# A change to a kernel

A Trainium2 kernel in Tile for eight cores. Each change is traced through the code before it is run; then its result is given, and at the end why.

## The inputs

From the reference program:

~~~python
kernel_name = 'mk_recurrent_d1_jaxref_r4_74a9dc'
~~~

The reference program's inputs, by name, type and shape, before any split over the cores:

~~~text
L0_attn_x: bfloat16 [8, 512, 256]
L0_attn_Wq: bfloat16 [256, 256]
L0_attn_bq: bfloat16 [256]
L0_attn_Wdown: bfloat16 [256, 64]
L0_attn_bdown: bfloat16 [64]
L0_attn_Wup: bfloat16 [64, 512]
L0_attn_bup: bfloat16 [512]
L0_attn_Wout: bfloat16 [256, 256]
L0_attn_bout: bfloat16 [256]
L0_ffn_W_qkv: bfloat16 [256, 768]
L0_ffn_b_qkv: bfloat16 [768]
L0_ffn_W_gate: bfloat16 [256, 8]
L0_ffn_b_gate: bfloat16 [8]
L0_ffn_W_experts: bfloat16 [8, 256, 256]
L0_ffn_b_experts: bfloat16 [8, 256]
~~~

## The kernel

This version passes the check below.

~~~python
import ml_dtypes
import numpy as np
import concourse.bass as bass
import concourse.tile as tile
from concourse import mybir
from concourse.libnrt import (
    PhysicalAddress,
    get_dma_mask_from_physical,
    logical_to_physical_core_id,
)
_N_CORES = 8
F32 = mybir.dt.float32
BF16 = mybir.dt.bfloat16
ACTF = mybir.ActivationFunctionType
ALU = mybir.AluOpType
AX = mybir.AxisListType
ENG = mybir.EngineType
T, D, H, HD, E, DL = 512, 256, 16, 16, 8, 64
NT = T // 128
NG = 4
def input_shard_spec():
    return {"L0_attn_x": (("core_a", "core_b", "hbm"), None, None)}
def _view(t, off, dims):
    b = t[:] if not isinstance(t, bass.AP) else t
    return bass.AP(b.tensor, b.offset + off, [b.ap[0], *[list(d) for d in dims]])
def _route(arm):
    base = arm.logical - arm.logical % 8
    phys = lambda r: logical_to_physical_core_id(base + r, arm.node_id_4, trn_type="TRN2")
    dst = phys(0)
    masks = [get_dma_mask_from_physical(phys(r), dst) for r in range(8)]
    return arm.logical % 8, masks, PhysicalAddress.from_phys(dst, node_id=arm.node_id_4)
def kernel(tc: tile.TileContext, ins: dict, outs: list) -> None:
    nc = tc.nc
    ins = {k: v[tuple(slice(None) for _ in v.shape)] for k, v in ins.items()}
    x_in = ins["L0_attn_x"][0]
    out = outs[0][:, :, :]
    ident_d = nc.inline_tensor(np.eye(128, dtype=np.float32).astype(ml_dtypes.bfloat16), name="ident_c")
    ind_d = nc.inline_tensor(np.repeat(np.eye(8, dtype=np.float32), 16, axis=0).astype(ml_dtypes.bfloat16), name="ind_c")
    with (
        tc.tile_pool(name="const", bufs=1) as cp,
        tc.tile_pool(name="work", bufs=2) as wp,
        tc.tile_pool(name="pp", bufs=5) as pp,
        tc.tile_pool(name="dram", bufs=1, space=bass.MemoryType.DRAM) as dp,
    ):
        recv = cp.tile([128, 8, NT, D], BF16, name="recv")
        safe = cp.tile([1, 8, 8], F32, name="safe")
        again = cp.tile([128, 8, NT * D], BF16, name="again")
        with tc.collective(
            replica_groups=[list(range(8))], shared_outs=[recv[:], safe[:], again[:]], sems=NT + 3
        ) as cc:
            with tc.manual_schedule(engines={ENG.PE, ENG.SP}):
                _body(tc, nc, ins, x_in, out, ident_d, ind_d, cp, wp, pp, dp, recv, safe, again, cc)
def _body(tc, nc, ins, x_in, out, ident_d, ind_d, cp, wp, pp, dp, recv, safe, again, cc):
    pa = tc.tile_pool(name="pa", bufs=8, space=bass.MemoryType.PSUM)
    mp = pa.__enter__()
    x_sb = cp.tile([128, NT, D], BF16, name="x_sb")
    xv = x_in.rearrange("(t p) d -> p t d", p=128)
    nc.sync.dma_start(out=x_sb[:, 0:2, :], in_=xv[:, 0:2, :])
    nc.scalar.dma_start(out=x_sb[:, 2:4, :], in_=xv[:, 2:4, :])
    ident = cp.tile([128, 128], BF16, name="ident")
    nc.sync.dma_start(out=ident[:], in_=ident_d[:, :])
    wqkv = cp.tile([128, 2, 3 * D], BF16, name="wqkv")
    wqv = ins["L0_ffn_W_qkv"].rearrange("(k p) c -> p k c", p=128)
    nc.sync.dma_start(out=wqkv[:, 0, :], in_=wqv[:, 0, :])
    nc.scalar.dma_start(out=wqkv[:, 1, :], in_=wqv[:, 1, :])
    bqkv = cp.tile([1, 3 * D], BF16, name="bqkv")
    nc.scalar.dma_start(out=bqkv[:], in_=ins["L0_ffn_b_qkv"].unsqueeze(0))
    wg = cp.tile([128, 2, E], BF16, name="wg")
    nc.sync.dma_start(out=wg[:], in_=ins["L0_ffn_W_gate"].rearrange("(k p) c -> p k c", p=128))
    bg = cp.tile([128, E], BF16, name="bg")
    nc.sync.dma_start(out=bg[:], in_=ins["L0_ffn_b_gate"].unsqueeze(0).broadcast_to([128, E]))
    wdn = cp.tile([128, 2, DL], BF16, name="wdn")
    nc.sync.dma_start(out=wdn[:], in_=ins["L0_attn_Wdown"].rearrange("(k p) c -> p k c", p=128))
    bdn = cp.tile([1, DL], BF16, name="bdn")
    nc.sync.dma_start(out=bdn[:], in_=ins["L0_attn_bdown"].unsqueeze(0))
    wup = cp.tile([128, 2 * D], BF16, name="wup")
    nc.gpsimd.memset(wup[:], 0.0)
    nc.sync.dma_start(out=wup[0:DL, :], in_=ins["L0_attn_Wup"][:, :])
    nc.sync.dma_start(out=wup[DL:DL + 1, :], in_=ins["L0_attn_bup"].unsqueeze(0))
    wq = cp.tile([128, 2, D], BF16, name="wq")
    nc.sync.dma_start(out=wq[:], in_=ins["L0_attn_Wq"].rearrange("(k p) c -> p k c", p=128))
    bqb = cp.tile([128, D], BF16, name="bqb")
    nc.sync.dma_start(out=bqb[:], in_=ins["L0_attn_bq"].unsqueeze(0).broadcast_to([128, D]))
    we = cp.tile([128, 2, E, D], BF16, name="we")
    for k in range(2):
        nc.sync.dma_start(
            out=we[:, k, :, :],
            in_=ins["L0_ffn_W_experts"][:, k * 128:(k + 1) * 128, :].rearrange("e p f -> p e f"),
        )
    be = cp.tile([128, D], BF16, name="be")
    nc.gpsimd.memset(be[:], 0.0)
    nc.sync.dma_start(out=be[0:E, :], in_=ins["L0_ffn_b_experts"][:, :])
    nc.sync.dma_start(out=be[32:33, :], in_=ins["L0_ffn_b_qkv"][2 * D:3 * D].unsqueeze(0))
    wo = cp.tile([128, 2, D], BF16, name="wo")
    nc.sync.dma_start(out=wo[:], in_=ins["L0_attn_Wout"].rearrange("(k p) c -> p k c", p=128))
    bo = cp.tile([128, D], BF16, name="bo")
    nc.sync.dma_start(out=bo[:], in_=ins["L0_attn_bout"].unsqueeze(0).broadcast_to([128, D]))
    ones = cp.tile([1, 1], BF16, name="ones")
    nc.vector.memset(ones[:], 1.0)
    rall = cp.tile([128, 2, NT, H], F32, name="rall")
    ones_p = cp.tile([128, 1], BF16, name="ones_p")
    nc.vector.memset(ones_p[:], 1.0)
    eps = cp.tile([128, 1], F32, name="eps")
    nc.vector.memset(eps[:], 1e-5)
    kbd = [cp.tile([128, T // 16, 128], BF16, name=f"kbd{i}") for i in range(2)]
    vbd = [cp.tile([128, T // 16, 128], BF16, name=f"vbd{i}") for i in range(2)]
    warm = cp.tile([128, 512], BF16, name="warm")
    nc.vector.memset(warm[:], 0.0)
    nc.vector.memset(kbd[0][:], 0.0)
    ind = cp.tile([128, 8], BF16, name="ind")
    nc.gpsimd.dma_start(out=ind[:], in_=ind_d[:, :])
    latT = cp.tile([128, T], BF16, name="latT")
    nc.gpsimd.memset(latT[DL:128, :], 0.0)
    nc.gpsimd.memset(latT[DL:DL + 1, :], 1.0)
    vF = cp.tile([128, NT, H, HD + 1], BF16, name="vF")
    nc.gpsimd.memset(vF[:, :, :, HD:HD + 1], 1.0)
    cT = cp.tile([128, T], BF16, name="cT")
    nc.gpsimd.memset(cT[:], 0.0)
    nc.gpsimd.memset(cT[32:33, :], 1.0)
    io = cp.tile([128, E], F32, name="io")
    for e in range(E):
        nc.gpsimd.memset(io[:, e:e + 1], float(e))
    for z in (vbd[0], kbd[1], vbd[1]):
        nc.gpsimd.memset(z[:], 0.0)
    wps = mp.tile([128, 512], F32, name="wps", tag="b")
    for _ in range(10):
        nc.tensor.matmul(wps[:], lhsT=warm[:, 0:128], rhs=warm[:], start=True, stop=True)
    st = cp.tile([128, NT, 6], F32, name="st")
    mv = cp.tile([128, NT, 2], F32, name="mv")
    sd = cp.tile([128, NT], F32, name="sd")
    rstd = cp.tile([128, NT], F32, name="rstd")
    xn = cp.tile([128, NT, D], BF16, name="xn")
    xnT = cp.tile([128, 2, T], BF16, name="xnT")
    nc.scalar.activation(out=sd[:, 0:1], in_=eps[:], func=ACTF.Sqrt)
    for hf in range(2):
        h2 = slice(2 * hf, 2 * hf + 2)
        for t in (2 * hf, 2 * hf + 1):
            nc.vector.bn_stats(out=st[:, t, :], in_=x_sb[:, t, :])
            nc.vector.bn_aggr(out=mv[:, t, :], in_=st[:, t, :])
        nc.scalar.activation(out=sd[:, h2], in_=mv[:, h2, 1], func=ACTF.Sqrt, bias=eps[:, 0:1])
    edum = cp.tile([128, 1], F32, name="edum")
    nc.scalar.activation(out=edum[:], in_=sd[:, 3:4], func=ACTF.Exp, scale=0.0)
    def ln(hf):
        h2 = slice(2 * hf, 2 * hf + 2)
        nc.vector.reciprocal(out=rstd[:, h2], in_=sd[:, h2])
        pt = mp.tile([128, 2, 512], BF16, name="pt", tag="b")
        for t in (2 * hf, 2 * hf + 1):
            nc.vector.tensor_scalar(
                out=xn[:, t, :], in0=x_sb[:, t, :], scalar1=mv[:, t, 0:1], scalar2=rstd[:, t:t + 1],
                op0=ALU.subtract, op1=ALU.mult,
            )
            for k in range(2):
                nc.tensor.transpose(
                    out=pt[:, k, (t % 2) * 128:(t % 2 + 1) * 128], in_=xn[:, t, k * 128:(k + 1) * 128],
                    identity=ident[:]
                )
        nc.vector.tensor_copy(out=xnT[:, :, hf * 256:hf * 256 + 256], in_=pt[:, :, 0:256])
    def head(g, j):
        o, b = divmod(g, 2)
        return 8 * b + 2 * j + o
    bF = cp.tile([128, 4], F32, name="bF")
    bd = cp.tile([DL, 1], F32, name="bd")
    def biases():
        pbq = mp.tile([128, 512], F32, name="pbq", tag="b")
        for b in range(2):
            for i in range(2):
                nc.tensor.matmul(pbq[:, 2 * b + i:2 * b + i + 1],
                                 lhsT=bqkv[0:1, i * D + 128 * b:i * D + 128 * b + 128], rhs=ones[0:1, 0:1],
                                 start=True, stop=True)
        nc.tensor.matmul(pbq[0:DL, 8:9], lhsT=bdn[0:1, :], rhs=ones[0:1, 0:1], start=True, stop=True)
        nc.vector.tensor_copy(out=bF[:], in_=pbq[:, 0:4])
        nc.vector.tensor_copy(out=bd[:], in_=pbq[0:DL, 8:9])
    qkF = [cp.tile([128, 2, T], BF16, name=f"qkF{g}") for g in range(NG)]
    def projF(b, lo, hi):
        cs = slice(lo, hi)
        for i in range(2):
            ps = mp.tile([128, 512], F32, name="ps", tag="b")
            for k in range(2):
                nc.tensor.matmul(ps[:, 0:hi - lo], lhsT=wqkv[:, k, i * D + 128 * b:i * D + 128 * b + 128],
                                 rhs=xnT[:, k, cs], start=(k == 0), stop=(k == 1))
            bias = bF[:, 2 * b + i:2 * b + i + 1]
            if i == 1:
                nc.scalar.activation(out=qkF[b][:, i, cs], in_=ps[:, 0:hi - lo], func=ACTF.Identity, bias=bias)
            else:
                nc.vector.tensor_scalar(out=qkF[b][:, i, cs], in0=ps[:, 0:hi - lo], scalar1=bias, scalar2=None,
                                        op0=ALU.add)
        if hi == T:
            nc.sync.dma_start(out=qkF[2 + b][0:112, :, :], in_=qkF[b][16:128, :, :])
    def projVF(t2):
        ps = mp.tile([128, 512], F32, name="ps", tag="b")
        for t in (2 * t2, 2 * t2 + 1):
            for k in range(2):
                nc.tensor.matmul(
                    ps[:, (t % 2) * D:(t % 2 + 1) * D], lhsT=xnT[:, k, t * 128:(t + 1) * 128],
                    rhs=wqkv[:, k, 2 * D:3 * D], start=(k == 0), stop=(k == 1),
                )
        nc.vector.tensor_copy(
            out=vF[:, 2 * t2:2 * t2 + 2, :, 0:HD], in_=ps[:].rearrange("p (t h d) -> p t h d", t=2, h=H)
        )
    moe_sb = cp.tile([128, NT, D], F32, name="moe_sb")
    s_sb = cp.tile([128, NT, D], F32, name="s_sb")
    acc = {}
    def scores(us, sc):
        for kt in range(NT):
            for i, (c, g, j) in enumerate(us):
                r = slice(32 * j, 32 * j + 16)
                nc.tensor.matmul(
                    sc[:, i, kt * 128:(kt + 1) * 128], lhsT=qkF[g][r, 1, kt * 128:(kt + 1) * 128],
                    rhs=qkF[g][r, 0, c * 128:(c + 1) * 128], start=True, stop=True,
                )
    def pvmul(u, p):
        for c, g, j in (u,):
            if c not in acc:
                acc[c] = [accp.tile([128, H, HD + 1], F32, name="accF", tag="acc"), 0]
            a = acc[c][0]
            h = head(g, j)
            for kt in range(NT):
                nc.tensor.matmul(a[:, h, :], lhsT=p[:, kt * 128:(kt + 1) * 128], rhs=vF[:, kt, h, :],
                                 start=(kt == 0), stop=(kt == NT - 1))
            acc[c][1] += 1
            if c < NT - 1:
                if acc[c][1] == H:
                    fin1(c, 0, H)
            elif acc[c][1] == H // 2:
                fin1(c, 0, H // 2)
                fin2(c, 0, H // 2)
                store(c, 0, H // 2)
            elif acc[c][1] == H:
                fin1(c, H // 2, H)
                fin2(c, H // 2, H)
                store(c, H // 2, H)
    zs = [cp.tile([128, D], F32, name=f"z{c}") for c in range(NT)]
    ys = [cp.tile([128, D], BF16, name=f"y{c}") for c in range(NT)]
    def fin1(c, h0, h1):
        with tc.high_priority():
            a = acc[c][0]
            n = h1 - h0
            rec = rall[:, 0, c, h0:h1]
            nc.vector.reciprocal(out=rec, in_=a[:, h0:h1, HD])
            nc.vector.tensor_tensor(
                out=zs[c][:, h0 * HD:h1 * HD].rearrange("p (h d) -> p h d", h=n), in0=a[:, h0:h1, 0:HD],
                in1=rec.unsqueeze(2).broadcast_to([128, n, HD]), op=ALU.mult,
            )
    def fin2(c, h0=0, h1=H):
        cs = slice(h0 * HD, h1 * HD)
        n = (h1 - h0) * HD
        z, y = zs[c][:, cs], ys[c][:, cs]
        nc.vector.tensor_tensor(out=z, in0=z, in1=moe_sb[:, c, cs], op=ALU.add)
        th = wp.tile([128, D], F32, name="th")
        nc.scalar.activation(out=th[:, 0:n], in_=z, func=ACTF.Tanh, scale=0.5)
        u = wp.tile([128, D], F32, name="u")
        nc.vector.tensor_tensor(out=u[:, 0:n], in0=z, in1=s_sb[:, c, cs], op=ALU.mult)
        w = wp.tile([128, D], F32, name="w")
        nc.vector.scalar_tensor_tensor(out=w[:, 0:n], in0=th[:, 0:n], scalar=1.0, in1=u[:, 0:n], op0=ALU.add, op1=ALU.mult)
        nc.vector.tensor_tensor(out=y, in0=w[:, 0:n], in1=x_sb[:, c, cs], op=ALU.add)
        send(c, cs)
    def sem_of(c, cs):
        return cc.sems[c + (cs.start > 0)]
    def send(c, cs):
        for arm in tc.SwitchCoreId([ENG.Pool]):
            rank, masks, dst = _route(arm)
            cc.remote_dma(
                recv[:, rank, c, cs], ys[c][:, cs], remote_sem=sem_of(c, cs), pid=dst.pnc, routing_id=dst.rid,
                dma_engine_mask=masks[rank],
            )
    def store(c, h0=0, h1=H):
        cs = slice(h0 * HD, h1 * HD)
        ov = out.rearrange("r (c p) d -> c p r d", p=128)
        for arm in tc.SwitchCoreId([ENG.Pool, ENG.SP]):
            rank, masks, dst = _route(arm)
            if rank == 0:
                cc.wait_inc(sem_of(c, cs), sum(m.bit_count() for m in masks), acquire=[recv[:, :, c, cs]])
                nc.sync.dma_start(out=ov[c][:, :, cs], in_=recv[:, :, c, cs])
    NB = T // 8
    bo2 = cp.tile([128, D], F32, name="bo2")
    qd = cp.tile([128, NT, HD, H], BF16, name="qd")
    kd = cp.tile([128, NT, HD, H], BF16, name="kd")
    vn = cp.tile([128, NT, H, HD], BF16, name="vn")
    qD = dp.tile([T, D], BF16, name="qD")
    kD = dp.tile([T, D], BF16, name="kD")
    vD = dp.tile([T, D], BF16, name="vD")
    oD = dp.tile([T, D], BF16, name="oD")
    dD = dp.tile([T, H], F32, name="dD")
    qx = [cp.tile([128, NB // 2, H], BF16, name=f"qx{i}") for i in range(2)]
    def lat(hf):
        cs = slice(hf * 256, hf * 256 + 256)
        pl = mp.tile([128, 512], F32, name="pl", tag="b")
        for k in range(2):
            nc.tensor.matmul(pl[0:DL, 0:256], lhsT=wdn[:, k, :], rhs=xnT[:, k, cs], start=(k == 0), stop=(k == 1))
        nc.vector.tensor_scalar(out=latT[0:DL, cs], in0=pl[0:DL, 0:256], scalar1=bd[:, 0:1], scalar2=None, op0=ALU.add)
    def L_proj(t):
        ts_ = slice(t * 128, (t + 1) * 128)
        pk = mp.tile([128, 512], F32, name="pk", tag="b")
        nc.tensor.matmul(pk[:], lhsT=latT[:, ts_], rhs=wup[:], start=True, stop=True)
        pkv = pk[:].rearrange("p (g d) -> p g d", g=H)
        nc.scalar.copy(out=kd[:, t, :, :], in_=pkv[:, :, 0:16].rearrange("p g d -> p d g"))
        nc.scalar.copy(out=vn[:, t, :, :], in_=pkv[:, :, 16:32])
        pq = mp.tile([128, 512], F32, name="pq", tag="b")
        for k in range(2):
            nc.tensor.matmul(pq[:, 0:D], lhsT=xnT[:, k, ts_], rhs=wq[:, k, :], start=(k == 0), stop=(k == 1))
        nc.vector.tensor_tensor(
            out=qd[:, t, :, :], in0=pq[:, 0:D].rearrange("p (h d) -> p d h", h=H),
            in1=bqb[:].rearrange("p (h d) -> p d h", h=H), op=ALU.add,
        )
    def L_shuffle(hf):
        rows, tt = slice(hf * 256, hf * 256 + 256), slice(2 * hf, 2 * hf + 2)
        n = slice(hf * (NB // 2), (hf + 1) * (NB // 2))
        for sb, dr in ((kd, kD), (qd, qD), (vn, vD)):
            nc.sync.dma_start(out=dr[rows, :].rearrange("(t p) c -> p t c", p=128),
                              in_=sb[:, tt, :, :].rearrange("p t a b -> p t (a b)"))
        for eng, dr, bd_ in ((nc.sync, kD, kbd), (nc.gpsimd, vD, vbd)):
            src = dr[rows, :].rearrange("(n t) (d g) -> t d n g", t=8, d=16)
            for t8 in range(8):
                eng.dma_start(out=bd_[hf][16 * t8:16 * t8 + 16, :, 16 * t8:16 * t8 + 16], in_=src[t8])
            if dr is kD:
                nc.sync.dma_start(out=qx[hf][:], in_=qD[rows, :].rearrange("(n t) (d h) -> (t d) n h", t=8, d=16))
    et, dn = {}, {}
    def L_scores(hf, sc):
        for n in range(NB // 2):
            nc.tensor.matmul(sc[:, 0, n * H:(n + 1) * H], lhsT=kbd[hf][:, n, :], rhs=qx[hf][:, n, :], start=True, stop=True)
    def L_exp(hf, sc):
        et[hf] = wp.tile([128, NB // 2, H], BF16, name="et")
        nc.scalar.activation(out=et[hf][:].rearrange("p n h -> p (n h)"), in_=sc[:, 0, :], func=ACTF.Exp, scale=0.25)
    def L_pv(hf, sc):
        nc.tensor.matmul(sc[0:8, 1, :], lhsT=ind[:], rhs=et[hf][:].rearrange("p n h -> p (n h)"), start=True, stop=True)
        for n in range(NB // 2):
            nc.tensor.matmul(sc[:, 0, n * H:(n + 1) * H], lhsT=vbd[hf][:, n, :], rhs=et[hf][:, n, :], start=True, stop=True)
    def L_ev(hf, sc):
        rows = slice(hf * 256, hf * 256 + 256)
        dS = wp.tile([8, NB // 2, H], F32, name="dS")
        nc.vector.tensor_copy(out=dS[:].rearrange("p n h -> p (n h)"), in_=sc[0:8, 1, :])
        oS = wp.tile([128, NB // 2, H], BF16, name="oS")
        with tc.high_priority():
            nc.vector.tensor_copy(out=oS[:].rearrange("p n h -> p (n h)"), in_=sc[:, 0, :])
        nc.sync.dma_start(out=dD[rows, :].rearrange("(n t) h -> t n h", t=8), in_=dS[:])
        nc.sync.dma_start(out=oD[rows, :].rearrange("(n t) (d h) -> (t d) n h", t=8, d=16), in_=oS[:])
        dt_ = wp.tile([128, 2, H], F32, name="dt")
        nc.sync.dma_start(out=dt_[:], in_=dD[rows, :].rearrange("(t p) h -> p t h", p=128))
        ot = wp.tile([128, 2, HD, H], BF16, name="ot")
        nc.sync.dma_start(out=ot[:].rearrange("p t d h -> p t (d h)"), in_=oD[rows, :].rearrange("(t p) c -> p t c", p=128))
        dn[hf] = [dt_, ot]
    def L_tr(hf):
        dt_, ot = dn[hf]
        rc = rall[:, 1, 2 * hf:2 * hf + 2, :]
        nc.vector.reciprocal(out=rc, in_=dt_[:])
        o = wp.tile([128, 2, H, HD], BF16, name="oL")
        po = mp.tile([128, 2, 2, 256], BF16, name="po", tag="b")
        for i in range(2):
            nc.vector.tensor_tensor(out=o[:, i, :, :].rearrange("p h d -> p d h"), in0=ot[:, i, :, :],
                                    in1=rc[:, i, :].unsqueeze(1).broadcast_to([128, HD, H]), op=ALU.mult)
            for k in range(2):
                nc.tensor.transpose(out=po[:, i, k, 0:128], in_=_view(o, i * D + k * 128, [[1, 128]]), identity=ident[:])
        oT = wp.tile([128, 2, 2, 128], BF16, name="oT")
        nc.vector.tensor_copy(out=oT[:], in_=po[:, :, :, 0:128])
        dn[hf] = oT
    def L_out(hf):
        oT = dn[hf]
        pso = mp.tile([128, 2, D], F32, name="pso", tag="b")
        for i in range(2):
            for k in range(2):
                nc.tensor.matmul(pso[:, i, :], lhsT=oT[:, i, k, :], rhs=wo[:, k, :], start=(k == 0), stop=(k == 1))
        nc.vector.scalar_tensor_tensor(
            out=s_sb[:, 2 * hf:2 * hf + 2, :], in0=pso[:], scalar=0.5,
            in1=bo2[:].unsqueeze(1).broadcast_to([128, 2, D]), op0=ALU.mult, op1=ALU.add,
        )
    def gating1():
        pg = mp.tile([128, 512], F32, name="pg", tag="b")
        for t in range(NT):
            for k in range(2):
                nc.tensor.matmul(pg[:, t * E:(t + 1) * E], lhsT=xnT[:, k, t * 128:(t + 1) * 128],
                                 rhs=wg[:, k, :], start=(k == 0), stop=(k == 1))
        lg = cp.tile([128, NT, E], F32, name="lg")
        nc.vector.tensor_tensor(
            out=lg[:], in0=pg[:, 0:NT * E].rearrange("p (t e) -> p t e", t=NT),
            in1=bg[:].unsqueeze(1).broadcast_to([128, NT, E]), op=ALU.add,
        )
        m8 = cp.tile([128, NT, E], F32, name="m8")
        i8 = cp.tile([128, NT, E], mybir.dt.uint32, name="i8")
        for t in range(NT):
            nc.vector.max(out=m8[:, t, :], in_=lg[:, t, :])
            nc.vector.max_index(out=i8[:, t, :], in_max=m8[:, t, :], in_values=lg[:, t, :])
        idx = cp.tile([128, NT, 2], F32, name="idx")
        nc.vector.tensor_copy(out=idx[:], in_=i8[:, :, 0:2])
        dl = cp.tile([128, NT, E], F32, name="dl")
        nc.vector.tensor_tensor(out=dl[:], in0=lg[:], in1=m8[:, :, 0:1].broadcast_to([128, NT, E]), op=ALU.subtract)
        eg = cp.tile([128, NT, E], F32, name="eg")
        nc.scalar.activation(out=eg[:], in_=dl[:], func=ACTF.Exp)
        sg = cp.tile([128, NT], F32, name="sg")
        nc.vector.tensor_reduce(out=sg[:], in_=eg[:], axis=AX.X, op=ALU.add)
        rg = cp.tile([128, NT], F32, name="rg")
        nc.vector.reciprocal(out=rg[:], in_=sg[:])
        mk = cp.tile([128, NT, 2, E], F32, name="mk")
        iob = io[:].unsqueeze(1).broadcast_to([128, NT, E])
        for i in range(2):
            nc.vector.tensor_tensor(out=mk[:, :, i, :], in0=iob, in1=idx[:, :, i:i + 1].broadcast_to([128, NT, E]),
                                    op=ALU.is_equal)
        nc.vector.tensor_tensor(out=mk[:, :, 0, :], in0=mk[:, :, 0, :], in1=mk[:, :, 1, :], op=ALU.add)
        nc.vector.tensor_tensor(out=eg[:], in0=eg[:], in1=rg[:].unsqueeze(2).broadcast_to([128, NT, E]), op=ALU.mult)
        cb = cp.tile([128, NT, E], BF16, name="cb")
        nc.vector.tensor_tensor(out=cb[:], in0=eg[:], in1=mk[:, :, 0, :], op=ALU.mult)
        return cb
    def gating2(cb):
        pc = mp.tile([128, 1024], BF16, name="pc", tag="b")
        for t in range(NT):
            nc.tensor.transpose(out=pc[0:E, t * 128:(t + 1) * 128], in_=cb[:, t, :], identity=ident[:])
        nc.vector.tensor_copy(out=cT[0:E, :], in_=pc[0:E, 0:T])
        cd = dp.tile([E, T], BF16, name="cd")
        nc.sync.dma_start(out=cd[:], in_=cT[0:E, :])
        for hf in range(2):
            cbc = cp.tile([128, E, 256], BF16, name=f"cbc{hf}")
            nc.sync.dma_start(
                out=cbc[:], in_=cd[:, hf * 256:hf * 256 + 256].unsqueeze(0).broadcast_to([128, E, 256])
            )
            st_moe["b", hf] = cbc
            st_moe["xs", hf] = cp.tile([128, E, 2, 256], BF16, name=f"xs{hf}")
        return cT
    st_moe = {}
    def moe_xs(hf, e0):
        cbc, xs = st_moe["b", hf], st_moe["xs", hf]
        for e in range(e0, e0 + 4):
            nc.vector.tensor_tensor(
                out=xs[:, e, :, :], in0=xnT[:, :, hf * 256:hf * 256 + 256],
                in1=cbc[:, e, :].unsqueeze(1).broadcast_to([128, 2, 256]), op=ALU.mult
            )
    def moe_mm(t, part):
        cT, xs = st_moe["c"], st_moe["xs", t // 2]
        ts_ = slice(t * 128, (t + 1) * 128)
        if part == 0:
            st_moe[t] = mp.tile([128, 512], F32, name="pm", tag="b")
            nc.tensor.matmul(st_moe[t][:, 0:D], lhsT=cT[:, ts_], rhs=be[:], start=True, stop=False)
        pm = st_moe[t]
        for i in range((0, 5, 11)[part], (5, 11, 16)[part]):
            e, k = divmod(i, 2)
            nc.tensor.matmul(pm[:, 0:D], lhsT=xs[:, e, k, (t % 2) * 128:(t % 2) * 128 + 128], rhs=we[:, k, e, :],
                             start=False, stop=(i == 15))
        if part == 2:
            nc.vector.tensor_copy(out=moe_sb[:, t, :], in_=pm[:, 0:D])
    ok1 = cp.tile([128, 2, NT, H], BF16, name="ok1")
    ok = cp.tile([128, 2 * NT * H], BF16, name="ok")
    LO, HI = 1e-25, 1e25
    def check(lo, hi):
        o1 = ok1[:].rearrange("p a t h -> p (a t h)")[:, lo:hi]
        r = rall[:].rearrange("p a t h -> p (a t h)")[:, lo:hi]
        nc.vector.tensor_scalar(out=o1, in0=r, scalar1=LO, scalar2=None, op0=ALU.is_gt)
        nc.vector.scalar_tensor_tensor(out=ok[:, lo:hi], in0=r, scalar=HI, in1=o1, op0=ALU.is_lt, op1=ALU.mult)
    def guard():
        with (
            tc.tile_pool(name="fb", bufs=2, space=bass.MemoryType.PSUM, reuse_waits="tile") as fp,
            tc.tile_pool(name="fs", bufs=1, reuse_waits="tile") as fs,
        ):
            _guard(fp, fs)
    def _guard(fp, fs):
        N = 2 * NT * H
        pf = fp.tile([128, 512], F32, name="pf", tag="s")
        nc.tensor.matmul(pf[0:1, 0:N], lhsT=ones_p[:], rhs=ok[:], start=True, stop=True)
        mine = cp.tile([1, 8], F32, name="mine")
        nc.vector.tensor_reduce(out=mine[:], in_=pf[0:1, 0:N].rearrange("p (a b) -> p a b", a=8), axis=AX.X, op=ALU.min)
        sem = cc.sems[NT + 1]
        inc = cc.remote_dma_broadcast_einops(safe[:], mine[:], remote_sem=sem, repeat="R p f -> S p R f")
        cc.wait_inc(sem, 16, acquire=[safe[:]])
        low = cp.tile([1, 1], F32, name="low")
        nc.vector.tensor_reduce(out=low[:], in_=safe[:].rearrange("p r a -> p (r a)"), axis=AX.X, op=ALU.min)
        flag = cp.tile([1, 1], mybir.dt.int32, name="flag")
        nc.vector.tensor_scalar(out=flag[:], in0=low[:], scalar1=127.5, scalar2=None, op0=ALU.is_lt)
        bad = nc.values_load(flag[0:1, 0:1], min_val=0, max_val=1)
        with tc.If(bad > 0):
            fallback(fp, fs)
    def fallback(fp, fs):
        y2 = fs.tile([128, NT, D], BF16, name="y2")
        with tc.For_i(0, NT, 1) as t:
            row = lambda a: _view(a[:, bass.ds(t, 1)], 0, [[1, D]])
            S = fs.tile([128, H, H], F32, name="S")
            oL = fs.tile([128, D], F32, name="oL2")
            for h0 in (0, 8):
                prod = fs.tile([128, 8, H, HD], F32, name="prod")
                q = _view(qd[:, bass.ds(t, 1)], h0, [[1, 8], [0, H], [H, HD]])
                k = _view(kd[:, bass.ds(t, 1)], 0, [[0, 8], [1, H], [H, HD]])
                nc.vector.tensor_tensor(out=prod[:], in0=q, in1=k, op=ALU.mult)
                nc.vector.tensor_reduce(out=S[:, h0:h0 + 8, :], in_=prod[:], axis=AX.X, op=ALU.add)
            mx = fs.tile([128, H], F32, name="mx")
            nc.vector.tensor_reduce(out=mx[:], in_=S[:], axis=AX.X, op=ALU.max)
            nc.vector.tensor_tensor(out=S[:], in0=S[:], in1=mx[:].unsqueeze(2).broadcast_to([128, H, H]),
                                    op=ALU.subtract)
            nc.scalar.activation(out=S[:], in_=S[:], func=ACTF.Exp, scale=0.25)
            nc.vector.tensor_reduce(out=mx[:], in_=S[:], axis=AX.X, op=ALU.add)
            nc.vector.reciprocal(out=mx[:], in_=mx[:])
            nc.vector.tensor_tensor(out=S[:], in0=S[:], in1=mx[:].unsqueeze(2).broadcast_to([128, H, H]),
                                    op=ALU.mult)
            for h0 in (0, 8):
                prod = fs.tile([128, 8, HD, H], F32, name="prod")
                p_ = _view(S, h0 * H, [[H, 8], [0, HD], [1, H]])
                v_ = _view(vn[:, bass.ds(t, 1)], 0, [[0, 8], [1, HD], [HD, H]])
                nc.vector.tensor_tensor(out=prod[:], in0=p_, in1=v_, op=ALU.mult)
                nc.vector.tensor_reduce(out=oL[:, h0 * HD:(h0 + 8) * HD].rearrange("p (h d) -> p h d", h=8), in_=prod[:],
                                        axis=AX.X, op=ALU.add)
            ob = fs.tile([128, D], BF16, name="ob")
            nc.vector.tensor_copy(out=ob[:], in_=oL[:])
            po = fp.tile([128, 4, 128], BF16, name="po2", tag="tr")
            for k in range(2):
                nc.tensor.transpose(out=po[:, k, :], in_=ob[:, k * 128:(k + 1) * 128], identity=ident[:])
            oT = fs.tile([128, 2, 128], BF16, name="oT2")
            nc.vector.tensor_copy(out=oT[:], in_=po[:, 0:2, :])
            ps = fp.tile([128, 512], F32, name="ps2", tag="s")
            for k in range(2):
                nc.tensor.matmul(ps[:, 0:D], lhsT=oT[:, k, :], rhs=wo[:, k, :], start=(k == 0), stop=(k == 1))
            s2 = fs.tile([128, D], F32, name="s2")
            nc.vector.scalar_tensor_tensor(out=s2[:], in0=ps[:, 0:D], scalar=0.5, in1=bo2[:], op0=ALU.mult, op1=ALU.add)
            z = fs.tile([128, D], F32, name="z2")
            qc = fs.tile([128, NG, 128], BF16, name="qc")
            for g in range(NG):
                nr = 128 if g < 2 else 112
                nc.vector.tensor_copy(out=qc[0:nr, g, :], in_=qkF[g][0:nr, 0, bass.ds(t * 128, 128)])
            for g in range(NG):
                for j in range(4):
                    h, r = head(g, j), slice(32 * j, 32 * j + 16)
                    ps = fp.tile([128, 512], F32, name="ps2", tag="s")
                    nc.tensor.matmul(ps[:], lhsT=qc[r, g, :], rhs=qkF[g][r, 1, :],
                                     start=True, stop=True)
                    m1 = fs.tile([128, 1], F32, name="m1")
                    nc.vector.tensor_reduce(out=m1[:], in_=ps[:], axis=AX.X, op=ALU.max)
                    nc.vector.tensor_scalar(out=m1[:], in0=m1[:], scalar1=-0.25, scalar2=None, op0=ALU.mult)
                    p = fs.tile([128, 512], BF16, name="p2")
                    nc.scalar.activation(out=p[:], in_=ps[:], func=ACTF.Exp, scale=0.25, bias=m1[:, 0:1])
                    tr = fp.tile([128, 4, 128], BF16, name="po2", tag="tr")
                    for kt in range(NT):
                        nc.tensor.transpose(out=tr[:, kt, :], in_=p[:, kt * 128:(kt + 1) * 128], identity=ident[:])
                    pT = fs.tile([128, 4, 128], BF16, name="pT")
                    nc.vector.tensor_copy(out=pT[:], in_=tr[:])
                    pv = fp.tile([128, 512], F32, name="pv2", tag="pv")
                    for kt in range(NT):
                        nc.tensor.matmul(pv[:, 0:HD + 1], lhsT=pT[:, kt, :], rhs=vF[:, kt, h, :],
                                         start=(kt == 0), stop=(kt == NT - 1))
                    r1 = fs.tile([128, 1], F32, name="r1")
                    nc.vector.reciprocal(out=r1[:], in_=pv[:, HD:HD + 1])
                    nc.vector.tensor_scalar(out=z[:, h * HD:(h + 1) * HD], in0=pv[:, 0:HD], scalar1=r1[:, 0:1],
                                            scalar2=None, op0=ALU.mult)
            nc.vector.tensor_tensor(out=z[:], in0=z[:], in1=row(moe_sb), op=ALU.add)
            th = fs.tile([128, D], F32, name="th2")
            nc.scalar.activation(out=th[:], in_=z[:], func=ACTF.Tanh, scale=0.5)
            nc.vector.tensor_tensor(out=z[:], in0=z[:], in1=s2[:], op=ALU.mult)
            nc.vector.scalar_tensor_tensor(out=z[:], in0=th[:], scalar=1.0, in1=z[:], op0=ALU.add, op1=ALU.mult)
            nc.vector.tensor_tensor(out=row(y2), in0=z[:], in1=row(x_sb), op=ALU.add)
        sem = cc.sems[NT + 2]
        cc.remote_dma_broadcast_einops(again[:], y2[:].rearrange("p t d -> p (t d)"), remote_sem=sem,
                                       repeat="R p f -> S p R f")
        cc.wait_inc(sem, 16, acquire=[again[:]])
        for r in range(8):
            nc.sync.dma_start(out=out[r].rearrange("(c p) d -> p c d", p=128),
                              in_=again[:, r, :].rearrange("p (c d) -> p c d", c=NT))
    for _ in range(1):
        ln(0)
        ln(1)
        biases()
        projF(0, 0, 256)
        lat(0)
        projF(0, 256, T)
        cb = gating1()
        L_proj(0)
        lat(1)
        L_proj(1)
        L_shuffle(0)
        projF(1, 0, T)
        projVF(0)
        L_proj(2)
        L_proj(3)
        projVF(1)
        st_moe["c"] = gating2(cb)
        L_shuffle(1)
    pa.__exit__(None, None, None)
    with (
        tc.tile_pool(name="sc", bufs=2, space=bass.MemoryType.PSUM, reuse_waits="tile") as scp,
        tc.tile_pool(name="acc", bufs=1, space=bass.MemoryType.PSUM, reuse_waits="tile") as accp,
        tc.tile_pool(name="misc", bufs=1, space=bass.MemoryType.PSUM, reuse_waits="tile") as mp,
    ):
        units = [(c, g, j) for c in range(NT) for g in ((0, 1, 2, 3) if c < NT - 1 else (0, 2, 1, 3)) for j in range(4)]
        groups = [units[0:2]] + [units[i:i + 3] for i in range(2, 62, 3)] + [units[62:64]]
        items = [("F", u) for u in groups]
        for pos, it in ((5, ("A", 0)), (8, ("B", 0)), (11, ("A", 1)), (14, ("B", 1))):
            items.insert(pos, it)
        bg = {}
        def at(i, *fns):
            bg.setdefault(i, []).extend(fns)
        at(0, lambda: moe_xs(0, 0))
        at(1, lambda: moe_xs(0, 4))
        at(3, lambda: moe_xs(1, 0))
        at(4, lambda: moe_xs(1, 4))
        for t, its in enumerate(((4, 5, 6), (7, 9, 10), (12, 13, 15), (18, 19, 20))):
            for part, i in enumerate(its):
                at(i, lambda t=t, part=part: moe_mm(t, part))
        at(14, lambda: nc.gpsimd.tensor_scalar(out=bo2[:], in0=bo[:], scalar1=0.5, scalar2=None, op0=ALU.mult))
        at(16, lambda: L_tr(0))
        at(17, lambda: L_out(0), lambda: fin2(0), lambda: store(0))
        at(18, lambda: fin2(1), lambda: store(1))
        at(21, lambda: L_tr(1))
        at(22, lambda: L_out(1))
        at(23, lambda: fin2(2), lambda: store(2), lambda: check(0, 48), lambda: check(64, 128))
        n = len(items)
        sct, pt = {}, {}
        def mm(i):
            kind, u = items[i]
            sct[i] = scp.tile([128, 3, T], F32, name="scores", tag="sc")
            {"F": scores, "A": L_scores, "B": L_pv}[kind](u, sct[i])
        def act(i):
            kind, u = items[i]
            if kind == "F":
                m = len(u)
                pt[i] = pp.tile([128, 3, T], BF16, name="p")
                nc.scalar.activation(out=pt[i][:, 0:m, :], in_=sct[i][:, 0:m, :], func=ACTF.Exp, scale=0.25)
            else:
                (L_exp if kind == "A" else L_ev)(u, sct[i])
        mm(0)
        pend = []
        for i in range(n):
            act(i)
            if i + 1 < n:
                mm(i + 1)
            for fn in bg.get(i, ()):
                fn()
            c0 = pend[0][0][0] if pend else None
            while pend and pend[0][0][0] == c0:
                pvmul(*pend.pop(0))
            if items[i][0] == "F":
                pend += [(u, pt[i][:, k, :]) for k, u in enumerate(items[i][1])]
        for u in pend:
            pvmul(*u)
        check(48, 64)
    guard()
~~~

## The check

Each version is built for the chip and then run in the instruction-level simulator with its race detector on. The run must end, and the outputs must be finite and agree with the reference within bounds. A version can fail by a data race, a semaphore race, a deadlock, NaN or inf, wrong values, a read of memory that it has not written, or a refusal by the build. The simulator fills memory that was never written with NaN and refuses most reads of bytes that still belong to an earlier tile. Tile gives a tile its slot at its first write; tiles of one tag take their slots in the order in which the code first writes them, while other ready work may be reordered; a deadlock over slots is found when the kernel is built.

## Change 1, to the kernel above

~~~diff
--- before.py
+++ after.py
@@ -179,13 +179,13 @@
                 nc.tensor.matmul(ps[:, 0:hi - lo], lhsT=wqkv[:, k, i * D + 128 * b:i * D + 128 * b + 128],
                                  rhs=xnT[:, k, cs], start=(k == 0), stop=(k == 1))
             bias = bF[:, 2 * b + i:2 * b + i + 1]
-            if i == 1:
+            if i == 1 or b == 1:
                 nc.scalar.activation(out=qkF[b][:, i, cs], in_=ps[:, 0:hi - lo], func=ACTF.Identity, bias=bias)
             else:
                 nc.vector.tensor_scalar(out=qkF[b][:, i, cs], in0=ps[:, 0:hi - lo], scalar1=bias, scalar2=None,
                                         op0=ALU.add)
-        if hi == T:
-            nc.sync.dma_start(out=qkF[2 + b][0:112, :, :], in_=qkF[b][16:128, :, :])
+    def shift(b):
+        nc.sync.dma_start(out=qkF[2 + b][0:112, :, :], in_=qkF[b][16:128, :, :])
     def projVF(t2):
         ps = mp.tile([128, 512], F32, name="ps", tag="b")
         for t in (2 * t2, 2 * t2 + 1):
@@ -252,7 +252,7 @@
         nc.vector.tensor_tensor(out=u[:, 0:n], in0=z, in1=s_sb[:, c, cs], op=ALU.mult)
         w = wp.tile([128, D], F32, name="w")
         nc.vector.scalar_tensor_tensor(out=w[:, 0:n], in0=th[:, 0:n], scalar=1.0, in1=u[:, 0:n], op0=ALU.add, op1=ALU.mult)
-        nc.vector.tensor_tensor(out=y, in0=w[:, 0:n], in1=x_sb[:, c, cs], op=ALU.add)
+        nc.vector.scalar_tensor_tensor(out=y, in0=w[:, 0:n], scalar=0.5, in1=x_sb[:, c, cs], op0=ALU.mult, op1=ALU.add)
         send(c, cs)
     def sem_of(c, cs):
         return cc.sems[c + (cs.start > 0)]
@@ -272,7 +272,6 @@
                 cc.wait_inc(sem_of(c, cs), sum(m.bit_count() for m in masks), acquire=[recv[:, :, c, cs]])
                 nc.sync.dma_start(out=ov[c][:, :, cs], in_=recv[:, :, c, cs])
     NB = T // 8
-    bo2 = cp.tile([128, D], F32, name="bo2")
     qd = cp.tile([128, NT, HD, H], BF16, name="qd")
     kd = cp.tile([128, NT, HD, H], BF16, name="kd")
     vn = cp.tile([128, NT, H, HD], BF16, name="vn")
@@ -302,36 +301,37 @@
             out=qd[:, t, :, :], in0=pq[:, 0:D].rearrange("p (h d) -> p d h", h=H),
             in1=bqb[:].rearrange("p (h d) -> p d h", h=H), op=ALU.add,
         )
-    def L_shuffle(hf):
+    def L_store(hf):
         rows, tt = slice(hf * 256, hf * 256 + 256), slice(2 * hf, 2 * hf + 2)
-        n = slice(hf * (NB // 2), (hf + 1) * (NB // 2))
-        for sb, dr in ((kd, kD), (qd, qD), (vn, vD)):
+        for sb, dr in ((kd, kD), (vn, vD), (qd, qD)):
             nc.sync.dma_start(out=dr[rows, :].rearrange("(t p) c -> p t c", p=128),
                               in_=sb[:, tt, :, :].rearrange("p t a b -> p t (a b)"))
-        for eng, dr, bd_ in ((nc.sync, kD, kbd), (nc.gpsimd, vD, vbd)):
-            src = dr[rows, :].rearrange("(n t) (d g) -> t d n g", t=8, d=16)
-            for t8 in range(8):
-                eng.dma_start(out=bd_[hf][16 * t8:16 * t8 + 16, :, 16 * t8:16 * t8 + 16], in_=src[t8])
-            if dr is kD:
-                nc.sync.dma_start(out=qx[hf][:], in_=qD[rows, :].rearrange("(n t) (d h) -> (t d) n h", t=8, d=16))
+    def L_bd(eng, hf, dr, bd_):
+        src = dr[hf * 256:hf * 256 + 256, :].rearrange("(n t) (d g) -> t d n g", t=8, d=16)
+        for t8 in range(8):
+            eng.dma_start(out=bd_[hf][16 * t8:16 * t8 + 16, :, 16 * t8:16 * t8 + 16], in_=src[t8])
+    def L_load(hf):
+        L_bd(nc.sync, hf, kD, kbd)
+        L_bd(nc.gpsimd, hf, vD, vbd)
+        nc.sync.dma_start(out=qx[hf][:], in_=qD[hf * 256:hf * 256 + 256, :].rearrange("(n t) (d h) -> (t d) n h", t=8, d=16))
     et, dn = {}, {}
     def L_scores(hf, sc):
         for n in range(NB // 2):
-            nc.tensor.matmul(sc[:, 0, n * H:(n + 1) * H], lhsT=kbd[hf][:, n, :], rhs=qx[hf][:, n, :], start=True, stop=True)
+            nc.tensor.matmul(sc[:, 2, n * H:(n + 1) * H], lhsT=kbd[hf][:, n, :], rhs=qx[hf][:, n, :], start=True, stop=True)
     def L_exp(hf, sc):
         et[hf] = wp.tile([128, NB // 2, H], BF16, name="et")
-        nc.scalar.activation(out=et[hf][:].rearrange("p n h -> p (n h)"), in_=sc[:, 0, :], func=ACTF.Exp, scale=0.25)
+        nc.scalar.activation(out=et[hf][:].rearrange("p n h -> p (n h)"), in_=sc[:, 2, :], func=ACTF.Exp, scale=0.25)
     def L_pv(hf, sc):
         nc.tensor.matmul(sc[0:8, 1, :], lhsT=ind[:], rhs=et[hf][:].rearrange("p n h -> p (n h)"), start=True, stop=True)
         for n in range(NB // 2):
-            nc.tensor.matmul(sc[:, 0, n * H:(n + 1) * H], lhsT=vbd[hf][:, n, :], rhs=et[hf][:, n, :], start=True, stop=True)
+            nc.tensor.matmul(sc[:, 2, n * H:(n + 1) * H], lhsT=vbd[hf][:, n, :], rhs=et[hf][:, n, :], start=True, stop=True)
     def L_ev(hf, sc):
         rows = slice(hf * 256, hf * 256 + 256)
         dS = wp.tile([8, NB // 2, H], F32, name="dS")
-        nc.vector.tensor_copy(out=dS[:].rearrange("p n h -> p (n h)"), in_=sc[0:8, 1, :])
         oS = wp.tile([128, NB // 2, H], BF16, name="oS")
         with tc.high_priority():
-            nc.vector.tensor_copy(out=oS[:].rearrange("p n h -> p (n h)"), in_=sc[:, 0, :])
+            nc.vector.tensor_copy(out=dS[:].rearrange("p n h -> p (n h)"), in_=sc[0:8, 1, :])
+            nc.vector.tensor_copy(out=oS[:].rearrange("p n h -> p (n h)"), in_=sc[:, 2, :])
         nc.sync.dma_start(out=dD[rows, :].rearrange("(n t) h -> t n h", t=8), in_=dS[:])
         nc.sync.dma_start(out=oD[rows, :].rearrange("(n t) (d h) -> (t d) n h", t=8, d=16), in_=oS[:])
         dt_ = wp.tile([128, 2, H], F32, name="dt")
@@ -359,9 +359,8 @@
         for i in range(2):
             for k in range(2):
                 nc.tensor.matmul(pso[:, i, :], lhsT=oT[:, i, k, :], rhs=wo[:, k, :], start=(k == 0), stop=(k == 1))
-        nc.vector.scalar_tensor_tensor(
-            out=s_sb[:, 2 * hf:2 * hf + 2, :], in0=pso[:], scalar=0.5,
-            in1=bo2[:].unsqueeze(1).broadcast_to([128, 2, D]), op0=ALU.mult, op1=ALU.add,
+        nc.vector.tensor_tensor(
+            out=s_sb[:, 2 * hf:2 * hf + 2, :], in0=pso[:], in1=bo[:].unsqueeze(1).broadcast_to([128, 2, D]), op=ALU.add
         )
     def gating1():
         pg = mp.tile([128, 512], F32, name="pg", tag="b")
@@ -406,14 +405,16 @@
         nc.vector.tensor_copy(out=cT[0:E, :], in_=pc[0:E, 0:T])
         cd = dp.tile([E, T], BF16, name="cd")
         nc.sync.dma_start(out=cd[:], in_=cT[0:E, :])
-        for hf in range(2):
-            cbc = cp.tile([128, E, 256], BF16, name=f"cbc{hf}")
-            nc.sync.dma_start(
-                out=cbc[:], in_=cd[:, hf * 256:hf * 256 + 256].unsqueeze(0).broadcast_to([128, E, 256])
-            )
-            st_moe["b", hf] = cbc
-            st_moe["xs", hf] = cp.tile([128, E, 2, 256], BF16, name=f"xs{hf}")
-        return cT
+        st_moe["c"] = cT
+        return cd
+    def bcast(hf):
+        cd = st_moe["cd"]
+        cbc = cp.tile([128, E, 256], BF16, name=f"cbc{hf}")
+        nc.sync.dma_start(
+            out=cbc[:], in_=cd[:, hf * 256:hf * 256 + 256].unsqueeze(0).broadcast_to([128, E, 256])
+        )
+        st_moe["b", hf] = cbc
+        st_moe["xs", hf] = cp.tile([128, E, 2, 256], BF16, name=f"xs{hf}")
     st_moe = {}
     def moe_xs(hf, e0):
         cbc, xs = st_moe["b", hf], st_moe["xs", hf]
@@ -504,7 +505,7 @@
             for k in range(2):
                 nc.tensor.matmul(ps[:, 0:D], lhsT=oT[:, k, :], rhs=wo[:, k, :], start=(k == 0), stop=(k == 1))
             s2 = fs.tile([128, D], F32, name="s2")
-            nc.vector.scalar_tensor_tensor(out=s2[:], in0=ps[:, 0:D], scalar=0.5, in1=bo2[:], op0=ALU.mult, op1=ALU.add)
+            nc.vector.tensor_tensor(out=s2[:], in0=ps[:, 0:D], in1=bo[:], op=ALU.add)
             z = fs.tile([128, D], F32, name="z2")
             qc = fs.tile([128, NG, 128], BF16, name="qc")
             for g in range(NG):
@@ -539,7 +540,7 @@
             nc.scalar.activation(out=th[:], in_=z[:], func=ACTF.Tanh, scale=0.5)
             nc.vector.tensor_tensor(out=z[:], in0=z[:], in1=s2[:], op=ALU.mult)
             nc.vector.scalar_tensor_tensor(out=z[:], in0=th[:], scalar=1.0, in1=z[:], op0=ALU.add, op1=ALU.mult)
-            nc.vector.tensor_tensor(out=row(y2), in0=z[:], in1=row(x_sb), op=ALU.add)
+            nc.vector.scalar_tensor_tensor(out=row(y2), in0=z[:], scalar=0.5, in1=row(x_sb), op0=ALU.mult, op1=ALU.add)
         sem = cc.sems[NT + 2]
         cc.remote_dma_broadcast_einops(again[:], y2[:].rearrange("p t d -> p (t d)"), remote_sem=sem,
                                        repeat="R p f -> S p R f")
@@ -547,25 +548,26 @@
         for r in range(8):
             nc.sync.dma_start(out=out[r].rearrange("(c p) d -> p c d", p=128),
                               in_=again[:, r, :].rearrange("p (c d) -> p c d", c=NT))
-    for _ in range(1):
-        ln(0)
-        ln(1)
-        biases()
-        projF(0, 0, 256)
-        lat(0)
-        projF(0, 256, T)
-        cb = gating1()
-        L_proj(0)
-        lat(1)
-        L_proj(1)
-        L_shuffle(0)
-        projF(1, 0, T)
-        projVF(0)
-        L_proj(2)
-        L_proj(3)
-        projVF(1)
-        st_moe["c"] = gating2(cb)
-        L_shuffle(1)
+    ln(0)
+    ln(1)
+    biases()
+    projF(0, 0, 256)
+    lat(0)
+    projF(0, 256, T)
+    shift(0)
+    lat(1)
+    projF(1, 0, T)
+    shift(1)
+    L_proj(0)
+    L_proj(1)
+    L_store(0)
+    L_load(0)
+    cb = gating1()
+    L_proj(2)
+    L_proj(3)
+    L_store(1)
+    projVF(0)
+    projVF(1)
     pa.__exit__(None, None, None)
     with (
         tc.tile_pool(name="sc", bufs=2, space=bass.MemoryType.PSUM, reuse_waits="tile") as scp,
@@ -573,41 +575,57 @@
         tc.tile_pool(name="misc", bufs=1, space=bass.MemoryType.PSUM, reuse_waits="tile") as mp,
     ):
         units = [(c, g, j) for c in range(NT) for g in ((0, 1, 2, 3) if c < NT - 1 else (0, 2, 1, 3)) for j in range(4)]
-        groups = [units[0:2]] + [units[i:i + 3] for i in range(2, 62, 3)] + [units[62:64]]
-        items = [("F", u) for u in groups]
-        for pos, it in ((5, ("A", 0)), (8, ("B", 0)), (11, ("A", 1)), (14, ("B", 1))):
-            items.insert(pos, it)
+        SIZES = {0: 2, 6: ("A", 0), 8: ("B", 0), 10: ("A", 1), 12: ("B", 1)}
+        items, k = [], 0
+        while k < len(units):
+            w = SIZES.get(len(items), 3)
+            L, m = (w, 2 if w[0] == "A" else 1) if isinstance(w, tuple) else (None, w)
+            items.append((units[k:k + m], L))
+            k += m
         bg = {}
         def at(i, *fns):
             bg.setdefault(i, []).extend(fns)
-        at(0, lambda: moe_xs(0, 0))
-        at(1, lambda: moe_xs(0, 4))
-        at(3, lambda: moe_xs(1, 0))
-        at(4, lambda: moe_xs(1, 4))
-        for t, its in enumerate(((4, 5, 6), (7, 9, 10), (12, 13, 15), (18, 19, 20))):
+        def gate2():
+            st_moe["cd"] = gating2(cb)
+            bcast(0)
+            L_load(1)
+            bcast(1)
+        def filler(k):
+            f = mp.tile([128, 512], F32, name="fil", tag="b")
+            for _ in range(k):
+                nc.tensor.matmul(f[:], lhsT=warm[:, 0:128], rhs=warm[:], start=True, stop=True)
+        at(0, gate2)
+        for i in range(1, 6):
+            at(i, lambda: filler(2))
+        at(4, lambda: moe_xs(0, 0))
+        at(5, lambda: moe_xs(0, 4))
+        at(7, lambda: moe_xs(1, 0))
+        at(8, lambda: moe_xs(1, 4))
+        for t, its in enumerate(((6, 7, 8), (9, 10, 11), (12, 13, 14), (17, 18, 19))):
             for part, i in enumerate(its):
                 at(i, lambda t=t, part=part: moe_mm(t, part))
-        at(14, lambda: nc.gpsimd.tensor_scalar(out=bo2[:], in0=bo[:], scalar1=0.5, scalar2=None, op0=ALU.mult))
-        at(16, lambda: L_tr(0))
-        at(17, lambda: L_out(0), lambda: fin2(0), lambda: store(0))
-        at(18, lambda: fin2(1), lambda: store(1))
-        at(21, lambda: L_tr(1))
-        at(22, lambda: L_out(1))
-        at(23, lambda: fin2(2), lambda: store(2), lambda: check(0, 48), lambda: check(64, 128))
+        at(15, lambda: L_tr(0))
+        at(16, lambda: L_out(0), lambda: fin2(0), lambda: store(0))
+        at(17, lambda: fin2(1), lambda: store(1))
+        at(20, lambda: L_tr(1))
+        at(21, lambda: L_out(1), lambda: fin2(2), lambda: store(2), lambda: check(0, 48), lambda: check(64, 128))
         n = len(items)
         sct, pt = {}, {}
         def mm(i):
-            kind, u = items[i]
+            us, L = items[i]
             sct[i] = scp.tile([128, 3, T], F32, name="scores", tag="sc")
-            {"F": scores, "A": L_scores, "B": L_pv}[kind](u, sct[i])
+            scores(us, sct[i])
+            if L:
+                {"A": L_scores, "B": L_pv}[L[0]](L[1], sct[i])
         def act(i):
-            kind, u = items[i]
-            if kind == "F":
-                m = len(u)
-                pt[i] = pp.tile([128, 3, T], BF16, name="p")
-                nc.scalar.activation(out=pt[i][:, 0:m, :], in_=sct[i][:, 0:m, :], func=ACTF.Exp, scale=0.25)
-            else:
-                (L_exp if kind == "A" else L_ev)(u, sct[i])
+            us, L = items[i]
+            m = len(us)
+            pt[i] = pp.tile([128, 3, T], BF16, name="p")
+            if L and L[0] == "B":
+                L_ev(L[1], sct[i])
+            nc.scalar.activation(out=pt[i][:, 0:m, :], in_=sct[i][:, 0:m, :], func=ACTF.Exp, scale=0.25)
+            if L and L[0] == "A":
+                L_exp(L[1], sct[i])
         mm(0)
         pend = []
         for i in range(n):
@@ -619,8 +637,7 @@
             c0 = pend[0][0][0] if pend else None
             while pend and pend[0][0][0] == c0:
                 pvmul(*pend.pop(0))
-            if items[i][0] == "F":
-                pend += [(u, pt[i][:, k, :]) for k, u in enumerate(items[i][1])]
+            pend += [(u, pt[i][:, k, :]) for k, u in enumerate(items[i][0])]
         for u in pend:
             pvmul(*u)
         check(48, 64)
~~~

### Trace

1. Hunks in order.
- `projF`: for b == 1 both evacuations go to ScalarE. The shift DMA becomes `shift(b)`.
- `fin2`: the last op becomes `w*0.5 + x`.
- `bo2` is removed.
- `L_shuffle` splits into `L_store`, `L_bd`, `L_load`. The stores run kD, vD, qD.
- Low-rank scores and PV move from `sc[:, 0]` to `sc[:, 2]`. The denominators stay in `sc[0:8, 1]`. The `dS` copy enters the high-priority block.
- `L_out` and the fallback add `bo` without the 0.5. The fallback's last op gets it.
- `gating2` returns `cd`. `bcast(hf)` is new.
- The prologue is reordered; `gating2` and `L_load(1)` move to item 0.
- Items become (units, L) pairs. `filler` is new on misc tag "b". The background positions shift.
- `mm` and `act` handle mixed items.

2. Algebra. The old form was x + (th+1)·z·(0.5·pso + 0.5·bo). The new form is x + 0.5·(th+1)·z·(pso + bo), which is equal. The fallback has `s2 = ps + bo` and `scalar=0.5` on `row(y2)`, so it gets the same factor once. Every `bo2` reader is gone: `L_out`, the fallback and the GpSimd producer. `bo` is loaded by DMA at the start as [128, D] BF16, and `unsqueeze(1).broadcast_to([128, 2, D])` matches `pso[:]`. The op has one PSUM input and one SBUF input, which is within VectorE's limit of one PSUM tensor.

3. `projF` and `shift`. For b = 0, `hi == T` used to fire after `projF(0, 256, T)`; `shift(0)` now follows that call. `projF(1, 0, T)` is followed by `shift(1)`. The columns of both i are written before the copy in each case. Rows 112 to 127 of `qkF[2]` and `qkF[3]` stay unwritten. The last row slice read is `slice(96, 112)`, and the fallback uses `nr = 112`. Those bytes are never touched.

4. Prologue readers. `L_proj(0)` reads `latT` columns 0–127, from `lat(0)`; `L_proj(2)` needs `lat(1)`, issued earlier. `L_store(0)` reads `kd`, `vn`, `qd` for t = 0, 1, after both projections. `L_load(0)` follows its stores, and `L_load(1)` in `gate2` follows `L_store(1)`. The DRAM dependencies are tracked per tile, so the GpSimd-issued vD reads wait for the SP-issued store.

5. Names. `bg = {}` overwrites the gate-bias tile. Does a closure read it afterwards? `gating1` does, but `cb = gating1()` runs before; `gating2` does not read `bg`. `k`, `w`, `L`, `m` become locals of `_body`; the nested functions bind their own. `mp` is rebound to the misc pool, so `gating2` at item 0 takes `pc` there: 1024 BF16 = 2 KiB, one bank. `st_moe["cd"]` is set before `bcast(0)` reads it, and `st_moe["c"]` before `moe_mm` at 6.

6. Item construction by hand. Item 0 has 2 units (k = 2). Items 1–5 have 3 each (17). Item 6 "A" has 2 (19), 7 has 3 (22), 8 "B" has 1 (23), 9 has 3 (26), 10 "A" has 2 (28), 11 has 3 (31), 12 "B" has 1 (32). Items 13–22 have 3 each (62), and item 23 slices to 2 (64). So n = 24 and the last background index, 21, is reached.

7. Overlap inside a mixed score tile. "A" puts units in `sc[:, 0:2]` and low-rank scores in `sc[:, 2]`. "B" puts one unit in `sc[:, 0]`, denominators in bank 1, PV in bank 2. `act` reads `0:m` with m = 2 or 1, so the main exp never reads a low-rank bank. `L_exp` reads 32·16 = 512 columns of bank 2, all written. Each matmul there is a closed group with `start=True`, so clearing bits in the bank costs no other columns their data. In "B" ScalarE reads bank 0 and VectorE banks 1 and 2, so no bank is shared.

8. Low-rank order. `mm(6)` is emitted at i = 5, `et[0]` at `act(6)`, `L_pv(0)` in `mm(8)` at i = 7, `L_ev(0)` at 8, `L_tr(0)` at 15. For the second half: `mm(10)` at 9, `et[1]` at 10, `mm(12)` at 11, `L_ev(1)` at 12, `L_tr(1)` at 20. Every producer precedes its consumer, and two `wp` slots per tag cover two halves.

9. Misc pool, one slot, tag "b". Could a held `pm` be blocked by a filler on the in-order PE stream? The sequence is `pc` at 0, `fil` at 1–5, `pm0` over 6–8, `pm1` over 9–11, `pm2` over 12–14, `po` 15, `pso` 16, `pm3` over 17–19, `po` 20, `pso` 21. No other tile's first write falls inside a `pm` span. The fillers have no reader, so their slot frees once PE has finished, and `warm` is memset early. PSUM totals 2·3 + 1 + 1 = 8 banks.

10. `acc`, one slot. c = 0 ends with unit 15 in item 5, popped at i = 6; the `while` stops at the change of c. Unit 16 is popped at i = 7, after `fin1(0)`. c = 1 ends in item 12, popped at 13. Unit 47 is in item 18 and popped at 19, before units 48 and 49 at 20. So each accumulator's last read is emitted before the next one's first write.

11. Readers of `moe_sb`, `s_sb`, `rall`. `fin2(0)` at 16 follows `L_out(0)`; `fin2(1)` at 17 follows `fin1(1)` at 13. `fin2(2)` at 21 follows `fin1(2)` at 19, `pm2` at 14 and `L_out(1)` listed ahead of it. `check(0, 48)` and `check(64, 128)` at 21 find `rall` filled by 19 and 20. The tight one is c = 3: units 48–55 end in item 20, popped at i = 21 after the background functions. That puts `fin2(3, 0, 8)` behind `L_out(1)` and behind `pm3`'s copy at 19.

12. MoE inputs. `xs` half 0 is written at 4 and 5, first read at 6; half 1 at 7 and 8, first read at 12. `cbc` comes from `bcast` at 0.

13. SP order. Could SP block on something behind itself? The `cd` store waits for PE transposes, which stand after `mm(0)` and `mm(1)`. Those need `qkF[0]` and `qkF[1]`, with no later SP work. `mm(3)` needs `shift(0)`, already ahead. Rank 0's `store(0)` wait at 16 comes after `L_ev(1)`'s DMAs at 12, so no rank's sends depend on DMAs behind that wait. Semaphore indices and counts are unchanged.

14. `pp` has five slots, and a `p` tile is consumed by i + 2 at the latest, so ScalarE never waits on a PE read behind it. SBUF shrinks by `bo2`'s 1 KiB.

15. Weighing: no fault came out of the trace. The riskiest new access is `fin2(3, 0, 8)` reading `s_sb` for chunk 3. It is closed by `at(21, lambda: L_out(1), ...)` running before the `pvmul` loop of i = 21. Next is the single misc slot, closed by the disjoint spans in step 9. What `reuse_waits="tile"` does in the builder is not printed. The forecast is a pass.

Verdict before the run: it passes the check (chance of passing: 86 in 100).

### Result

The version passed the check.

## Why change 1 passed

A near version read memory that it had not written, or went out of bounds:

~~~text
concourse.bass_interp.WorkerFailure: Worker process crashed during simulation: 1 (exit code 1), 2 (exit code 1), 3 (exit code 1), 4 (exit code 1), 5 (exit code 1), 6 (exit code 1), 7 (exit code 1), 8 (exit code 1)
Worker 1 raised RuntimeError: Attempt to read data for sbuf tensor s_sb_226 (id: 52) accessed memory that's uninitialized
(The other workers' errors are in this exception's `raised`, and on stderr.)
~~~

From that version to this one:

~~~diff
--- before.py
+++ after.py
@@ -576,5 +576,5 @@
     ):
         units = [(c, g, j) for c in range(NT) for g in ((0, 1, 2, 3) if c < NT - 1 else (0, 2, 1, 3)) for j in range(4)]
-        SIZES = {0: 2, 6: ("A", 0), 8: ("B", 0), 11: ("A", 1), 13: ("B", 1)}
+        SIZES = {0: 2, 6: ("A", 0), 8: ("B", 0), 10: ("A", 1), 12: ("B", 1)}
         items, k = [], 0
         while k < len(units):
@@ -596,5 +596,5 @@
                 nc.tensor.matmul(f[:], lhsT=warm[:, 0:128], rhs=warm[:], start=True, stop=True)
         at(0, gate2)
-        for i in range(1, 7):
+        for i in range(1, 6):
             at(i, lambda: filler(2))
         at(4, lambda: moe_xs(0, 0))
@@ -602,12 +602,12 @@
         at(7, lambda: moe_xs(1, 0))
         at(8, lambda: moe_xs(1, 4))
-        for t, its in enumerate(((7, 8, 9), (10, 11, 12), (13, 14, 15), (18, 19, 20))):
+        for t, its in enumerate(((6, 7, 8), (9, 10, 11), (12, 13, 14), (17, 18, 19))):
             for part, i in enumerate(its):
                 at(i, lambda t=t, part=part: moe_mm(t, part))
-        at(16, lambda: L_tr(0))
-        at(17, lambda: L_out(0), lambda: fin2(0), lambda: store(0))
-        at(18, lambda: fin2(1), lambda: store(1))
-        at(21, lambda: L_tr(1))
-        at(22, lambda: L_out(1), lambda: fin2(2), lambda: store(2), lambda: check(0, 48), lambda: check(64, 128))
+        at(15, lambda: L_tr(0))
+        at(16, lambda: L_out(0), lambda: fin2(0), lambda: store(0))
+        at(17, lambda: fin2(1), lambda: store(1))
+        at(20, lambda: L_tr(1))
+        at(21, lambda: L_out(1), lambda: fin2(2), lambda: store(2), lambda: check(0, 48), lambda: check(64, 128))
         n = len(items)
         sct, pt = {}, {}
~~~

The most fragile place is the first half of chunk 3. `pvmul` calls `fin2(c, 0, H // 2)` as soon as eight of its units are accumulated, and that call reads `s_sb[:, c, cs]` as `in1` of a multiply. Chunk 3 of `s_sb` is written only by `L_out(1)`.

Item 20 takes the count of units to 56, so units 53 to 55 are popped at i = 21, after that trip's `bg` functions. `at(21, lambda: L_out(1), ...)` therefore emits the write one call sequence before the read.

In the near version `SIZES` puts "A" and "B" at 6, 8, 11 and 13, but item 20 still ends at 56: after item 13 the count is 35, and seven items of 3 make 56. Its `at(22, lambda: L_out(1), ...)` comes a trip after `fin2(3, 0, 8)`. Nothing had written that chunk when the multiply was traced, so no dependency on the later write could hold it. The message names the tensor, "s_sb_226", "uninitialized"; by the code the part read is chunk 3, since every read of the other three chunks is emitted after the `L_out` call that writes them. The deciding rule is that dependencies are drawn in the order in which the code emits the accesses: a write emitted after its reader cannot feed it. The message confirms the effect.

On a chip. No chip run of this version is shown, and a pass in the simulator leaves that open.

The trace in hindsight. The forecast was right. Step 11 decided it: it put units 48 to 55 in items up to 20, the pop at i = 21, and `L_out(1)` ahead of the `pvmul` loop; step 15 named that same read as the riskiest. The near run fails on that very tensor. 

Recounted: 17, 19, 22, 23, 26, 28, 31, 32, then 62 after item 22, and 64 at item 23.

Step 15 left `reuse_waits="tile"` open. The pass shows no deadlock or race from it in this version, under the simulator only. Step 13 speaks of a wait in `store(0)`: `wait_inc` itself only declares a count and holds no engine, and what waits on SP is the following DMA that reads `recv`, which leaves the step's conclusion intact.

To carry over. When background work is moved along an item schedule, recount for every chunk, including one finished by halves, the trip at which its consumer is emitted, and check that the producer's call comes earlier in that trip or before it.
